# A change to a kernel

A Trainium2 kernel in Tile. Each change is traced through the code before it is run; then its result is given, and at the end why.

## The inputs

The reference program's inputs, by name, type and shape:

~~~text
x: float32 [8, 512, 512]
ctx_2048: float32 [8, 64, 512]
mask_BxS2_ik0: int32 [8, 64]
g_xattn: float32 [1]
g_ffn: float32 [1]
L0_xattn_Wq: float32 [512, 512]
L0_xattn_bq: float32 [512]
L0_xattn_Wk: float32 [512, 512]
L0_xattn_bk: float32 [512]
L0_xattn_Wv: float32 [512, 512]
L0_xattn_bv: float32 [512]
L0_xattn_Wo: float32 [512, 512]
L0_xattn_bo: float32 [512]
L0_xattn_ln_gamma: float32 [512]
L0_xattn_ln_beta: float32 [512]
L0_xattn_residual_scale: float32 []
L0_ffn_gate_w: float32 [2048, 512]
L0_ffn_gate_b: float32 [2048]
L0_ffn_val_w: float32 [2048, 512]
L0_ffn_val_b: float32 [2048]
L0_ffn_out_w: float32 [512, 2048]
L0_ffn_out_b: float32 [512]
~~~

## The kernel

This version passes the check below. Parts that the changes do not touch are left out, as marked.

~~~python
import math
from contextlib import ExitStack
import concourse.bass as bass
import concourse.tile as tile
from concourse import mybir
from concourse.masks import make_identity
from concourse._compat import with_exitstack
F32 = mybir.dt.float32
BF16 = mybir.dt.bfloat16
I32 = mybir.dt.int32
U8 = mybir.dt.uint8
AF = mybir.ActivationFunctionType
ALU = mybir.AluOpType
AX = mybir.AxisListType
P = 128
FLT_MAX = 3.4028234663852886e38
LIM = 1.0e4
EPS = 1e-5
RES_SCALE_MAX = 0.3
MAGIC = 12582912.0
QMAX = 127.0
@with_exitstack
def common_path(
# ... lines 24 to 42 left out
    gate_w: bass.AP,
    val_w: bass.AP,
    gv_rows: bass.AP,
    out_w: bass.AP,
    out_b: bass.AP,
    out: bass.AP,
):
    nc = tc.nc
    NT, D = x.shape
    T, B = mask.shape
    S = NT // B
    F = gate_w.shape[1]
    NH = 16
    HD = D // NH
    DC = D // P
    FC = F // P
    ST = S // P
    CT = B * T // P
    NW = 512
    ROWS = 32
    rsqrt_hd = 1.0 / max(math.sqrt(HD), 1e-8)
    assert D == NW and HD == 32 and T == 64 and DC == 4 and ST == 4 and F == 4 * NW
    const = ctx.enter_context(tc.tile_pool(name="const", bufs=1))
    xpool = ctx.enter_context(tc.tile_pool(name="xpool", bufs=1))
    work = ctx.enter_context(tc.tile_pool(name="work", bufs=1))
    psum = ctx.enter_context(tc.tile_pool(name="psum", bufs=4, space=bass.MemoryType.PSUM))
    psum4 = ctx.enter_context(tc.tile_pool(name="psum4", bufs=4, space=bass.MemoryType.PSUM))
    def bank(dtype=F32):
        return psum.tile([P, NW if dtype == F32 else 2 * NW], dtype, tag="bank", name="bank")
    def bcast(vec, dst):
        nc.sync.dma_start(out=dst, in_=vec.partition_broadcast(P))
    ident = const.tile([P, P], F32, name="ident")
    make_identity(nc, ident)
    ident16 = const.tile([P, P], BF16, name="ident16")
    nc.vector.tensor_copy(ident16, ident)
    ones = const.tile([P, P], F32, name="ones")
    nc.gpsimd.memset(ones, 1.0)
    mhalf = const.tile([P, ST], F32, name="mhalf")
    nc.gpsimd.memset(mhalf, -0.5)
    magic = const.tile([P, 1], F32, name="magic")
    nc.gpsimd.memset(magic, MAGIC)
    nmagic = const.tile([P, 1], F32, name="nmagic")
    nc.gpsimd.memset(nmagic, -MAGIC)
    kp = const.tile([P, DC, B, 2, T], F32, name="kp")
    vtok = const.tile([P, CT, D], F32, name="vtok")
    vp = []
    for i in range(2):
        v = const.tile([P, NH // 2, 2, HD + 1], F32, name=f"vp{i}")
# ... lines 91 to 95 left out
    kvp = kv.enter_context(tc.tile_pool(name="kv", bufs=1, side="right"))
    cT_in = kvp.tile([P, DC, B * T], F32, name="cT_in")
    wk_sb = kvp.tile([P, DC, D], F32, name="wk_sb")
    wv_sb = kvp.tile([P, DC, D], F32, name="wv_sb")
# ... lines 100 to 102 left out
    bk_sb = const.tile([P, DC], F32, name="bk_sb")
    nc.sync.dma_start(out=bk_sb, in_=bk)
    xt = {}
    def load_x(b):
        for t in range(b * ST, (b + 1) * ST):
            xt[t] = xpool.tile([P, D], F32, tag="x", name="x", bufs=16)
            nc.sync.dma_start(out=xt[t], in_=x[t * P : (t + 1) * P, :])
    load_x(0)
    nc.sync.dma_start(out=wv_sb, in_=wv.rearrange("(c p) o -> p c o", p=P))
    bv_bc = kvp.tile([P, D], F32, name="bv_bc")
    bcast(bv, bv_bc)
    wq_sb = const.tile([P, DC, D], F32, name="wq_sb")
    nc.sync.dma_start(out=wq_sb, in_=wq.rearrange("(c p) o -> p c o", p=P))
    bq_sb = const.tile([P, DC], F32, name="bq_sb")
    nc.sync.dma_start(out=bq_sb, in_=bq)
    mask_i = const.tile([P, B], I32, name="mask_i")
    for hh in range(2):
        nc.sync.dma_start(out=mask_i[hh * T : (hh + 1) * T, :], in_=mask)
    scal = const.tile([P, 3], F32, name="scal")
    for i, v in enumerate((g_xattn, g_ffn, rs_in)):
        bcast(v, scal[:, i : i + 1])
    gam_bc = const.tile([P, D], F32, name="gam_bc")
    bcast(ln_gamma, gam_bc)
    bet_bc = const.tile([P, D], F32, name="bet_bc")
    bcast(ln_beta, bet_bc)
    bo_bc = const.tile([P, D], F32, name="bo_bc")
    bcast(bo, bo_bc)
    wo_sb = const.tile([P, DC, D], F32, name="wo_sb")
    ob_bc = const.tile([P, D], F32, name="ob_bc")
    esc = const.tile([P, B], F32, name="esc")
    esh = const.tile([P, B], F32, name="esh")
    attend_f = const.tile([P, B], F32, name="attend_f")
    most = const.tile([P, B], F32, name="most")
    par = const.tile([P, 2], F32, name="par")
# ... lines 137 to 142 left out
    bkp = const.tile([P, 2, DC], F32, name="bkp")
    for q in range(2):
        nc.vector.tensor_scalar(bkp[:, q, :], bk_sb, par[:, q : q + 1], None, ALU.mult)
    def constants():
        nc.vector.tensor_copy(attend_f, mask_i)
        nc.vector.tensor_scalar(attend_f, attend_f, 0.5, None, ALU.is_gt)
        nc.vector.tensor_scalar(esc, attend_f, rsqrt_hd, None, ALU.mult)
        nc.vector.tensor_scalar(esh, attend_f, 50.0, -50.0, ALU.mult, ALU.add)
        nc.scalar.activation(tg, scal[:, 0:2], AF.Tanh)
        nc.vector.tensor_scalar(rs[:, 0:1], scal[:, 2:3], 0.0, RES_SCALE_MAX, ALU.max, ALU.min)
        nc.vector.tensor_tensor(rs[:, 1:2], rs[:, 0:1], rs[:, 0:1], ALU.mult)
        nc.vector.tensor_scalar(gam_bc, gam_bc, tg[:, 0:1], None, ALU.mult)
        nc.vector.tensor_scalar(bet_bc, bet_bc, tg[:, 0:1], None, ALU.mult)
    def sum_bounds():
        ps = bank()
        nc.tensor.matmul(ps[:, 0:B], ones, attend_f, start=True, stop=True)
        nc.vector.tensor_scalar(most, ps[:, 0:B], 0.5, 1e21, ALU.is_lt, ALU.mult)
        nc.vector.tensor_scalar(most, most, 1e9, None, ALU.add)
    tg = const.tile([P, 2], F32, name="tg")
    rs = const.tile([P, 2], F32, name="rs")
    mvall = const.tile([P, B * ST, 2], F32, name="mvall")
    ksum = const.tile([P, 2 * DC], F32, name="ksum")
    nok = const.tile([P, B], F32, name="nok")
    def rsqrt(dst, var, n=1):
        nc.vector.tensor_scalar(dst, var, EPS, None, ALU.add)
        nc.gpsimd.tensor_tensor(dst, dst, mhalf[:, :n], ALU.pow)
    st_ = {}
    def ln1_stats(b):
        mv = work.tile([P, ST, 2], F32, tag="ln1_mv", name="ln1_mv", bufs=2)
        for t in range(ST):
            st = work.tile([P, 6], F32, tag="ln1_st", name="ln1_st", bufs=2)
            nc.vector.bn_stats(st, xt[b * ST + t])
            nc.vector.bn_aggr(mv[:, t, :], st)
        rstd = work.tile([P, ST], F32, tag="ln1_r", name="ln1_r", bufs=2)
        rsqrt(rstd, mv[:, :, 1], ST)
        st_[b, "ln1"] = mv, rstd
    def ln1(b, t):
        mv, rstd = st_[b, "ln1"]
        if t == 0:
            st_[b, "hT"] = work.tile([P, DC, S], F32, tag="hT", name="hT")
        src = xt[b * ST + t]
        hs = work.tile([P, D], F32, tag="hs", name="hs", bufs=2)
        nc.vector.tensor_scalar(
            hs, src, mv[:, t, 0:1], rstd[:, t : t + 1], ALU.subtract, ALU.mult
        )
        nc.gpsimd.tensor_tensor(src, src, bet_bc, ALU.add)
        ps = bank()
        for c in range(DC):
            nc.tensor.transpose(ps[:, c * P : (c + 1) * P], hs[:, c * P : (c + 1) * P], ident)
        nc.scalar.copy(
            st_[b, "hT"][:, :, t * P : (t + 1) * P], ps.rearrange("p (c t) -> p c t", c=DC)
        )
    def queries(b, o):
        hT = st_[b, "hT"]
        ps = bank()
        for c in range(DC):
            nc.tensor.matmul(
                ps, wq_sb[:, c, o * P : (o + 1) * P], hT[:, c, :],
                start=(c == 0), stop=(c == DC - 1),
            )
        qT = work.tile([P, S], F32, tag="qT", name="qT", bufs=2)
        nc.scalar.activation(qT, ps, AF.Identity, bias=bq_sb[:, o : o + 1])
        st_[b, "qT", o] = qT
    def pair_up(b):
        src = vtok[(b % 2) * T : (b % 2 + 1) * T, b // 2, :].rearrange(
            "p (n h d) -> p n h d", h=2, d=HD
        )
        for hh in range(2):
            nc.gpsimd.tensor_copy(vp[b % 2][hh * T : (hh + 1) * T, :, hh, 0:HD], src[:, :, hh, :])
    def scores(b, o):
        qT = st_[b, "qT", o]
        pr = work.tile([P, 2, S], F32, tag="prob", name="prob", bufs=2)
        both = bank(), bank()
        for j, ps in enumerate(both):
            rows = slice(j * 2 * HD, (j + 1) * 2 * HD)
            nc.tensor.matmul(
                ps, kp[rows, o, b, :, :].rearrange("p q t -> p (q t)"), qT[rows, :],
                start=True, stop=True,
            )
        for j, ps in enumerate(both):
# ... lines 223 to 226 left out
    def values(b, o):
        pr = st_[b, "pr", o]
        if o == 0:
            st_[b, "rden"] = work.tile([P, DC, 2, 2, 4], F32, tag="rden", name="rden", bufs=2)
        ctok = work.tile([P, ST, P], F32, tag="ctok", name="ctok", bufs=2)
        for half in range(2):
            ps = bank()
            pc = ps[:, : 4 * 2 * (HD + 1)].rearrange("p (t n d) -> p t n d", t=2, d=HD + 1)
            for i in range(2):
                t = half * 2 + i
                for j in range(2):
                    nc.tensor.matmul(
                        pc[:, i, 2 * j : 2 * j + 2, :],
                        pr[:, j, t * P : (t + 1) * P],
                        vp[b % 2][:, 2 * o + j, :, :],
                        start=True, stop=True,
                    )
            rden = st_[b, "rden"][:, o, half, :, :].unsqueeze(3)
# ... lines 245 to 252 left out
    def ctx_T(b, o):
        ctok = st_[b, "ctok", o]
        cT = work.tile([P, S], F32, tag="cT", name="cT", bufs=DC)
        ps = bank()
        for t in range(ST):
            nc.tensor.transpose(ps[:, t * P : (t + 1) * P], ctok[:, t, :], ident)
        nc.scalar.copy(cT, ps)
        st_[b, "cT", o] = cT
    def check_sums(b):
        r = st_[b, "rden"].rearrange("p o h t n -> p (o h t n)")
        ok = work.tile([P, DC * 2 * 2 * 4], F32, tag="ok", name="ok", bufs=1)
        nc.vector.tensor_scalar(ok, r, most[:, b : b + 1], None, ALU.is_le)
        nc.vector.scalar_tensor_tensor(
            ok, r, 2e-22, ok, ALU.is_ge, ALU.mult, accum_out=nok[:, b : b + 1]
        )
    def project_out(b, t):
# ... lines 269 to 275 left out
        d = work.tile([P, D], F32, tag="d", name="d", bufs=4)
        nc.vector.tensor_tensor(d, ps, bo_bc, ALU.add)
        st = work.tile([P, 6], F32, tag="lnd_st", name="lnd_st", bufs=2)
# ... lines 279 to 282 left out
    def add_delta(b):
        a = work.tile([P, ST], F32, tag="lnd_a", name="lnd_a", bufs=2)
        nc.vector.tensor_scalar(
            a, mvall[:, b * ST : (b + 1) * ST, 1], rs[:, 1:2], None, ALU.mult
        )
        rsqrt(a, a, ST)
        nc.vector.tensor_scalar(a, a, rs[:, 0:1], None, ALU.mult)
        for t in range(ST):
            xs = xt[b * ST + t]
            nc.vector.scalar_tensor_tensor(
                xs, st_[b, "d", t], a[:, t : t + 1], xs, ALU.mult, ALU.add
            )
    def verdict():
        chk = work.tile([P, 4], F32, tag="chk", name="chk")
        ok = work.tile([P, B], F32, tag="chk_n", name="chk_n")
        nc.vector.tensor_scalar(ok, nok, DC * 16 - 0.5, None, ALU.is_gt)
        nc.vector.tensor_reduce(chk[:, 0:1], ok, AX.X, ALU.min)
        for i, t in enumerate((mvall.rearrange("p t s -> p (t s)"), ksum)):
            fin = work.tile([P, t.shape[1]], F32, tag=f"fin{i}", name=f"fin{i}")
# ... lines 302 to 305 left out
        ps = bank()
        nc.tensor.matmul(ps[:, 0:1], ones, chk[:, 3:4], start=True, stop=True)
        nc.vector.tensor_copy(bad, ps[:, 0:1])
    FP8 = mybir.dt.float8e4
    weights = {}
    gw = const.tile([P, 3], F32, name="gw")
    unit = const.tile([P, 3], F32, name="unit")
    for name, chunks in (("gate", DC), ("val", DC), ("out", FC)):
        weights[name] = const.tile([P, chunks, F * DC // chunks], FP8, name=f"{name}_tern")
    def ternary_load(name, w, chunks):
        per = chunks // DC
        part = []
        for q in range(DC):
            raw = stage.tile([P, F], F32, tag="wraw", name="wraw", bufs=DC)
            nc.sync.dma_start(
                out=raw.rearrange("p (c n) -> p c n", c=per),
                in_=w[q * per * P : (q + 1) * per * P, :].rearrange("(c p) n -> p c n", p=P),
            )
            part.append(raw)
        acc = stage.tile([P, DC], F32, tag="acc", name="acc", bufs=2)
        half = stage.tile([P, 3], F32, tag="half", name="half", bufs=2)
        st_[name] = part, half, acc
    def magnitude(name, q):
        part, _, acc = st_[name]
        junk = stage.tile([P, F], BF16, tag="wneg", name="junk", bufs=2)
        nc.scalar.activation(junk, part[q], AF.Abs, accum_out=acc[:, q : q + 1])
    def mean(i, name):
        _, half, acc = st_[name]
        tot = stage.tile([P, 1], F32, tag="tot", name="tot", bufs=2)
        nc.vector.tensor_reduce(tot, acc, AX.X, ALU.add)
        ps = bank()
        nc.tensor.matmul(ps[:, 0:1], ones, tot, start=True, stop=True)
        g = gw[:, i : i + 1]
        nc.vector.tensor_scalar(g, ps[:, 0:1], 1.0 / (F * D), 1e-5, ALU.mult, ALU.max)
        nc.vector.tensor_scalar(half[:, 0:1], g, 0.5, None, ALU.mult)
        nc.vector.tensor_scalar(half[:, 1:2], g, -0.5, None, ALU.mult)
        nc.vector.reciprocal(half[:, 2:3], g)
    def ternary(name, q, rounded):
        part, half, _ = st_[name]
        flat = weights[name].rearrange("p c n -> p (c n)").rearrange("p (q m) -> p q m", q=DC)
        if rounded:
            w = part[q]
            nc.scalar.activation(w, w, AF.Identity, scale=half[:, 2:3], bias=magic)
            nc.vector.tensor_scalar(w, w, MAGIC - 1.0, MAGIC + 1.0, ALU.max, ALU.min)
            nc.scalar.activation(
                flat[:, q, :], w, AF.Identity, bias=nmagic, saturate=False
            )
            return
        neg = stage.tile([P, F], BF16, tag="wneg", name="wneg", bufs=2)
        nc.vector.tensor_scalar(neg, part[q], half[:, 1:2], None, ALU.is_lt)
        nc.vector.scalar_tensor_tensor(
            flat[:, q, :], part[q], half[:, 0:1], neg, ALU.is_gt, ALU.subtract, saturate=False
        )
    brow = const.tile([4 * ROWS, 2, NW], BF16, name="brow")
    def bias_rows():
        bt = stage.tile([P, 2 * NW], F32, tag="wraw", name="bt", bufs=DC)
        nc.sync.dma_start(out=bt, in_=gv_rows)
        rg = stage.tile([P, 1], F32, tag="rg", name="rg")
        m3 = stage.tile([P, 3], F32, tag="m3", name="m3")
        for r in range(4):
            rows = slice(r * ROWS, (r + 1) * ROWS)
            nc.vector.reciprocal(rg[rows, :], gw[rows, r % 2 : r % 2 + 1])
        for i in range(3):
            nc.vector.tensor_reduce(
                m3[:, i : i + 1],
                ident.rearrange("p (r k) -> p r k", k=ROWS)[:, :, i : i + 7 : 3],
                AX.XY, ALU.add,
            )
        nc.vector.tensor_scalar(bt, bt, rg, None, ALU.mult)
        flat = brow.rearrange("p j n -> p (j n)")
        for i in range(3):
            bp = stage.tile([P, 2 * NW], BF16, tag="wneg", name="bp", bufs=2)
            nc.vector.tensor_copy(bp, bt)
            if i < 2:
                nc.vector.tensor_tensor(bt, bt, bp, ALU.subtract)
            if i == 0:
                nc.vector.tensor_scalar(flat, bp, m3[:, 0:1], None, ALU.mult)
            else:
                nc.vector.scalar_tensor_tensor(
                    flat, bp, m3[:, i : i + 1], flat, ALU.mult, ALU.add
                )
    U = []
    for i in range(2):
        u = const.tile([P, ST, P], BF16, name=f"U{i}")
        nc.gpsimd.memset(u, 0.0)
        U.append(u)
    def ffn_stats(b):
        mv = fp.tile([P, ST, 2], F32, tag="ln2_mv", name="ln2_mv", bufs=2)
        for i in range(ST):
            st = fp.tile([P, 6], F32, tag="ln2_st", name="ln2_st", bufs=2)
            nc.vector.bn_stats(st, xt[b * ST + i])
            nc.vector.bn_aggr(mv[:, i, :], st)
        rstd = fp.tile([P, ST], F32, tag="ln2_r", name="ln2_r", bufs=2)
        rsqrt(rstd, mv[:, :, 1], ST)
        gx = fp.tile([P, ST], F32, tag="x_g", name="x_g", bufs=2)
        h2s = []
        for i in range(ST):
            xs = xt[b * ST + i]
            h2 = fp.tile([P, D], F32, tag="h2", name="h2", bufs=ST)
            nc.vector.tensor_scalar(
                h2, xs, mv[:, i, 0:1], rstd[:, i : i + 1], ALU.subtract, ALU.mult
            )
            nc.gpsimd.tensor_tensor(xs, xs, ob_bc, ALU.add)
            nc.vector.tensor_reduce(
                gx[:, i : i + 1], h2, AX.X, ALU.max, apply_absolute_value=True
            )
            h2s.append(h2)
        nc.vector.tensor_scalar(gx, gx, 1e-5, 1.0 / QMAX, ALU.max, ALU.mult)
        s = fp.tile([P, ST], F32, tag="x_s", name="x_s", bufs=2)
        nc.vector.reciprocal(s, gx)
        sgv = fp.tile([P, 2, ST], F32, tag="sgv", name="sgv", bufs=2)
        for i in range(2):
            nc.vector.tensor_scalar(sgv[:, i, :], gx, unit[:, i : i + 1], None, ALU.mult)
        ub = fp.tile([P, ST, 3], BF16, tag="ub", name="ub", bufs=2)
        ur = fp.tile([P, ST], F32, tag="ur", name="ur", bufs=2)
        nc.vector.tensor_copy(ub[:, :, 0], s)
        nc.vector.tensor_tensor(ur, s, ub[:, :, 0], ALU.subtract)
        nc.vector.tensor_copy(ub[:, :, 1], ur)
        nc.vector.tensor_tensor(ub[:, :, 2], ur, ub[:, :, 1], ALU.subtract)
        u = U[b % 2]
        for r in range(4):
            nc.gpsimd.tensor_copy(
                u[:, :, r * ROWS : r * ROWS + 9].rearrange("p g (j i) -> p g j i", i=3),
                ub.unsqueeze(3).to_broadcast([P, ST, 3, 3]),
            )
        st_[b, "in"] = h2s, s, sgv, u
    def ffn_in(b, i):
        h2s, s, sgv, u = st_[b, "in"]
        h2 = h2s[i]
        nc.vector.tensor_scalar(h2, h2, s[:, i : i + 1], MAGIC, ALU.mult, ALU.add)
        xq = fp.tile([P, D], BF16, tag="xq", name="xq", bufs=2)
        nc.vector.tensor_scalar(xq, h2, MAGIC, None, ALU.subtract)
        ps = bank(BF16)
        for c in range(DC):
            nc.tensor.transpose(ps[:, c * P : (c + 1) * P], xq[:, c * P : (c + 1) * P], ident16)
        nc.tensor.transpose(ps[:, D : D + P], u[:, i, :], ident16)
        xqT = fp.tile([P, DC + 1, P], BF16, tag="xqT", name="xqT", bufs=2)
        nc.scalar.copy(xqT.rearrange("p c t -> p (c t)"), ps[:, : D + P])
        st_[b, "xqT", i] = xqT
        st_[b, "h", i] = None
    def ffn_mid(b, i, jj):
        xqT, sgv = st_[b, "xqT", i], st_[b, "in"][2]
        if jj == 0:
            st_[b, "h", i] = fp.tile([P, F], F32, tag="h", name="h", bufs=2)
        h = st_[b, "h", i]
        four = [psum4.tile([P, NW], F32, tag="four", name="four") for _ in range(4)]
        for r, ps in enumerate(four):
            rows = slice(r * ROWS, (r + 1) * ROWS)
            nc.tensor.matmul(ps, xqT[rows, DC, :], brow[rows, jj, :], start=True, stop=False)
        for r, ps in enumerate(four):
            cols = slice((2 * jj + r // 2) * NW, (2 * jj + r // 2 + 1) * NW)
            w = weights["val" if r % 2 else "gate"]
            for c in range(DC):
                nc.tensor.matmul(
                    ps, xqT[:, c, :], w[:, c, cols], start=False, stop=(c == DC - 1)
                )
        for k in range(2):
            cols = slice((2 * jj + k) * NW, (2 * jj + k + 1) * NW)
            gate = fp.tile([P, NW], F32, tag="gate", name="gate", bufs=3)
            nc.scalar.activation(gate, four[2 * k], AF.Silu, scale=sgv[:, 0, i : i + 1])
            nc.vector.scalar_tensor_tensor(
                h[:, cols], four[2 * k + 1], sgv[:, 1, i : i + 1], gate, ALU.mult, ALU.mult
            )
    def ffn_quant(b, i):
        h = st_[b, "h", i]
        gx = fp.tile([P, 1], F32, tag="h_g", name="h_g", bufs=4)
        nc.vector.tensor_reduce(gx, h, AX.X, ALU.max, apply_absolute_value=True)
        nc.vector.tensor_scalar(gx, gx, 1e-5, 1.0 / QMAX, ALU.max, ALU.mult)
        s = fp.tile([P, 1], F32, tag="h_s", name="h_s", bufs=4)
        nc.vector.reciprocal(s, gx)
        so = fp.tile([P, 1], F32, tag="so", name="so", bufs=4)
        nc.gpsimd.tensor_tensor(so, gx, unit[:, 2:3], ALU.mult)
        hqs = []
        for half in range(2):
            cols = slice(half * F // 2, (half + 1) * F // 2)
            hq = fp.tile([P, F // 2], BF16, tag="hq", name="hq", bufs=2)
            nc.scalar.activation(h[:, cols], h[:, cols], AF.Identity, scale=s, bias=magic)
            nc.vector.tensor_scalar(hq, h[:, cols], MAGIC, None, ALU.subtract)
            hqs.append(hq)
        st_[b, "hq", i] = hqs
        st_[b, "so", i] = so
    def ffn_T(b, i, half):
        hq = st_[b, "hq", i][half]
        per = FC // 2
        ps = bank(BF16)
        for c in range(per):
            nc.tensor.transpose(ps[:, c * P : (c + 1) * P], hq[:, c * P : (c + 1) * P], ident16)
        hqT = fp.tile([P, per, P], BF16, tag="hqT", name="hqT", bufs=2)
        nc.scalar.copy(hqT.rearrange("p c t -> p (c t)"), ps)
        st_[b, "hqT", i, half] = hqT
    def ffn_out(b, i):
        t = b * ST + i
        ps = bank()
        for c in range(FC):
            hqT = st_[b, "hqT", i, c // (FC // 2)]
            nc.tensor.matmul(
                ps, hqT[:, c % (FC // 2), :], weights["out"][:, c, :],
                start=(c == 0), stop=(c == FC - 1),
            )
        o = fp.tile([P, D], F32, tag="o", name="o", bufs=2)
        nc.vector.scalar_tensor_tensor(o, ps, st_[b, "so", i], xt[t], ALU.mult, ALU.add)
        nc.sync.dma_start(out=out[t * P : (t + 1) * P, :], in_=o)
    ln1_stats(0)
    kbanks = [bank() for _ in range(DC)]
    for c in range(DC):
        for o in range(DC):
            nc.tensor.matmul(
                kbanks[o], wk_sb[:, c, o * P : (o + 1) * P], cT_in[:, c, :],
                start=(c == 0), stop=(c == DC - 1),
            )
    for o in range(DC):
        for q in range(2):
            nc.scalar.activation(
                kp[:, o, :, q, :], kbanks[o].rearrange("p (b t) -> p b t", t=T), AF.Identity,
                scale=par[:, q : q + 1], bias=bkp[:, q, o : o + 1],
                accum_out=ksum[:, 2 * o + q : 2 * o + q + 1],
            )
    constants()
    for t in range(ST):
        ln1(0, t)
    for t in range(CT):
        ps = bank()
        for c in range(DC):
            nc.tensor.matmul(
                ps, cT_in[:, c, t * P : (t + 1) * P], wv_sb[:, c, :],
                start=(c == 0), stop=(c == DC - 1),
            )
        nc.vector.tensor_tensor(vtok[:, t, :], ps, bv_bc, ALU.add)
    kv.close()
    staging = ExitStack()
    stage = staging.enter_context(tc.tile_pool(name="stage", bufs=1, side="right"))
    pair_up(0)
    ternary_load("gate", gate_w, DC)
    nc.sync.dma_start(out=wo_sb, in_=wo.rearrange("(c p) o -> p c o", p=P))
    bcast(out_b, ob_bc)
    load_x(1)
    tiles = [(f, i) for f in range(B) for i in range(ST)]
    done = {"in": 0, "mid": 0, "out": 0}
    def feed_in():
        if done["in"] < len(tiles):
            ffn_in(*tiles[done["in"]])
            done["in"] += 1
    def feed(step):
        n = done["mid"]
        if step % 2 == 0:
            ffn_mid(*tiles[n], step // 2)
            return
        if n:
            ffn_T(*tiles[n - 1], step // 2)
        if step == 3:
            if n:
                ffn_out(*tiles[n - 1])
            ffn_quant(*tiles[n])
            done["mid"] += 1
    for b in range(B):
        if b > 1:
            ffn_stats(b - 2)
        if b:
            pair_up(b)
        if 0 < b < B - 1:
            load_x(b + 1)
        queries(b, 0)
        for o in range(DC):
            fed = (b == 2 and o > 1) or (b > 2 and o != 1)
            scores(b, o)
            if fed:
                feed(0)
            values(b, o)
            if o + 1 < DC:
                queries(b, o + 1)
            if fed:
                feed(1)
                feed(2)
            if b > 1 and o:
                feed_in()
            ctx_T(b, o)
            if fed:
                feed(3)
            if b == 0:
                magnitude("gate", o)
            if b == 1:
                ternary("val", o, o % 2 == 1)
        if b == 0:
            mean(0, "gate")
            sum_bounds()
            ternary_load("val", val_w, DC)
        if b == 1:
            ternary_load("out", out_w, FC)
        check_sums(b)
        if b + 1 < B:
            ln1_stats(b + 1)
        for t in range(ST):
            project_out(b, t)
            if b > 1:
                feed(t)
            if b + 1 < B:
                ln1(b + 1, t)
            if b == 0:
                ternary("gate", t, False)
                magnitude("val", t)
            if b == 1:
                magnitude("out", t)
        add_delta(b)
        if b == 0:
            mean(1, "val")
            nc.vector.tensor_scalar(ob_bc, ob_bc, tg[:, 1:2], None, ALU.mult)
        if b == 1:
            bias_rows()
            mean(2, "out")
            for q in range(DC):
                ternary("out", q, q % 2 == 1)
            nc.vector.tensor_copy(unit, gw)
            nc.vector.tensor_scalar(unit[:, 2:3], unit[:, 2:3], tg[:, 1:2], None, ALU.mult)
            staging.close()
            fp = ctx.enter_context(tc.tile_pool(name="fp", bufs=1, side="right"))
        if b > 1:
            feed_in()
        if b == B - 1:
            verdict()
    ffn_stats(B - 2)
    while done["mid"] < len(tiles):
        if tiles[done["mid"]] == (B - 2, 0):
            ffn_stats(B - 1)
        feed(0)
        feed_in()
        for step in range(1, 4):
            feed(step)
    for half in range(2):
        ffn_T(B - 1, ST - 1, half)
    ffn_out(B - 1, ST - 1)
@with_exitstack
def general_path(
    ctx: ExitStack,
    tc: tile.TileContext,
    x: bass.AP,
    cx: bass.AP,
    mask: bass.AP,
    g_xattn: bass.AP,
    g_ffn: bass.AP,
    rs_in: bass.AP,
    wq: bass.AP,
    wk: bass.AP,
    wv: bass.AP,
    wo: bass.AP,
    bq: bass.AP,
    bk: bass.AP,
    bv: bass.AP,
    bo: bass.AP,
    ln_gamma: bass.AP,
    ln_beta: bass.AP,
    gate_w: bass.AP,
    gate_b: bass.AP,
    val_w: bass.AP,
    val_b: bass.AP,
    out_w: bass.AP,
    out_b: bass.AP,
    out: bass.AP,
):
    nc = tc.nc
    NT, D = x.shape
    T, B = mask.shape
    S = NT // B
    F = gate_b.shape[0]
    NH = 16
    HD = D // NH
    DC = D // P
    FC = F // P
    ST = S // P
    NTILE = NT // P
    CT = B * T // P
    NW = 512
    rsqrt_hd = 1.0 / max(math.sqrt(HD), 1e-8)
    bound = 50.0 / rsqrt_hd
    assert D == NW and HD == 32 and T == 64 and DC == 4 and ST == 4
    const = ctx.enter_context(tc.tile_pool(name="const", bufs=1))
    wtern = ctx.enter_context(tc.tile_pool(name="wtern", bufs=1))
    x_lo = ctx.enter_context(tc.tile_pool(name="x_lo", bufs=1))
    psum = ctx.enter_context(tc.tile_pool(name="psum", bufs=8, space=bass.MemoryType.PSUM))
    def bank(dtype=F32):
        return psum.tile([P, NW if dtype == F32 else 2 * NW], dtype, tag="bank", name="bank")
    def bcast(vec, dst):
        nc.sync.dma_start(out=dst, in_=vec.partition_broadcast(P))
    ident = const.tile([P, P], F32, name="ident")
    make_identity(nc, ident)
    ident16 = const.tile([P, P], BF16, name="ident16")
    nc.vector.tensor_copy(ident16, ident)
    ones = const.tile([P, P], F32, name="ones")
    nc.gpsimd.memset(ones, 1.0)
    mhalf = const.tile([P, ST], F32, name="mhalf")
    nc.gpsimd.memset(mhalf, -0.5)
    N_LO = 3
    xt = [
        x_lo.tile([P, D], F32, tag=f"x{i}", name=f"x{i}") for i in range(N_LO * ST)
    ]
    def load_x(b):
        for t in range(b * ST, (b + 1) * ST):
            nc.sync.dma_start(out=xt[t], in_=x[t * P : (t + 1) * P, :])
    def rsqrt(dst, var, n=1):
        nc.vector.tensor_scalar(dst, var, EPS, None, ALU.add)
        nc.gpsimd.tensor_tensor(dst, dst, mhalf[:, :n], ALU.pow)
    def nan_to_num(dst, src, pool):
        neg = pool.tile([P, D], F32, tag="clean_neg", name="clean_neg")
        fin = pool.tile([P, D], U8, tag="clean_fin", name="clean_fin")
        nc.vector.tensor_scalar(dst, src, FLT_MAX, LIM, ALU.is_gt, ALU.mult)
        nc.vector.tensor_scalar(neg, src, -FLT_MAX, -LIM, ALU.is_lt, ALU.mult)
        nc.vector.tensor_tensor(dst, dst, neg, ALU.add)
        nc.vector.tensor_scalar(fin, src, 0.0, 0.0, ALU.mult, ALU.is_equal)
        nc.vector.copy_predicated(dst, fin, src)
    attn = ExitStack()
    apool = attn.enter_context(tc.tile_pool(name="apool", bufs=1))
    work = attn.enter_context(tc.tile_pool(name="work", bufs=1))
    kT = apool.tile([P, DC, B * T], F32, name="kT")
    vtok = apool.tile([P, CT, D], F32, name="vtok")
    kp = apool.tile([P, DC, 2 * T], F32, name="kp")
    vp = apool.tile([P, NH // 2, 2, HD + 1], F32, name="vp")
    nc.gpsimd.memset(kp, 0.0)
    nc.gpsimd.memset(vp, 0.0)
    for hh in range(2):
        nc.gpsimd.memset(vp[hh * T : (hh + 1) * T, :, hh, HD : HD + 1], 1.0 + 1e-8)
    kv = ExitStack()
    kvp = kv.enter_context(tc.tile_pool(name="kv", bufs=1, side="right"))
    craw = kvp.tile([P, CT, D], F32, name="craw")
    nc.sync.dma_start(out=craw, in_=cx.rearrange("(c p) d -> p c d", p=P))
    wk_sb = kvp.tile([P, DC, D], F32, name="wk_sb")
    nc.sync.dma_start(out=wk_sb, in_=wk.rearrange("(c p) o -> p c o", p=P))
    load_x(0)
    wq_sb = apool.tile([P, DC, D], F32, name="wq_sb")
    nc.sync.dma_start(out=wq_sb, in_=wq.rearrange("(c p) o -> p c o", p=P))
    bq_sb = apool.tile([P, DC], F32, name="bq_sb")
    nc.sync.dma_start(out=bq_sb, in_=bq)
    bk_sb = apool.tile([P, DC], F32, name="bk_sb")
    nc.sync.dma_start(out=bk_sb, in_=bk)
    mask_i = apool.tile([P, B], I32, name="mask_i")
    for hh in range(2):
        nc.sync.dma_start(out=mask_i[hh * T : (hh + 1) * T, :], in_=mask)
    bv_bc = kvp.tile([P, D], F32, name="bv_bc")
    bcast(bv, bv_bc)
    wv_sb = kvp.tile([P, DC, D], F32, name="wv_sb")
    nc.sync.dma_start(out=wv_sb, in_=wv.rearrange("(c p) o -> p c o", p=P))
    scal = const.tile([P, 3], F32, name="scal")
    for i, v in enumerate((g_xattn, g_ffn, rs_in)):
        bcast(v, scal[:, i : i + 1])
    bo_bc = apool.tile([P, D], F32, name="bo_bc")
    bcast(bo, bo_bc)
    gam_bc = apool.tile([P, D], F32, name="gam_bc")
    bcast(ln_gamma, gam_bc)
    bet_bc = apool.tile([P, D], F32, name="bet_bc")
    bcast(ln_beta, bet_bc)
    wo_sb = apool.tile([P, DC, D], F32, name="wo_sb")
    nc.sync.dma_start(out=wo_sb, in_=wo.rearrange("(c p) o -> p c o", p=P))
    hi = apool.tile([P, B], F32, name="hi")
    nc.vector.tensor_copy(hi, mask_i)
    nc.vector.tensor_scalar(hi, hi, 0.5, 2.0 * bound, ALU.is_gt, ALU.mult)
    nc.vector.tensor_scalar(hi, hi, -bound, None, ALU.add)
    tg = const.tile([P, 2], F32, name="tg")
    nc.scalar.activation(tg, scal[:, 0:2], AF.Tanh)
    rs = const.tile([P, 2], F32, name="rs")
    nc.vector.tensor_scalar(rs[:, 0:1], scal[:, 2:3], 0.0, RES_SCALE_MAX, ALU.max, ALU.min)
    nc.vector.tensor_tensor(rs[:, 1:2], rs[:, 0:1], rs[:, 0:1], ALU.mult)
    nc.vector.tensor_scalar(gam_bc, gam_bc, tg[:, 0:1], None, ALU.mult)
    nc.vector.tensor_scalar(bet_bc, bet_bc, tg[:, 0:1], None, ALU.mult)
    def layernorm_stats(src, tag):
        st = work.tile([P, 6], F32, tag=f"{tag}_st", name=f"{tag}_st", bufs=2)
        nc.vector.bn_stats(st, src)
        mv = work.tile([P, 2], F32, tag=f"{tag}_mv", name=f"{tag}_mv", bufs=6)
        nc.vector.bn_aggr(mv, st)
        return mv
    def ln1(b):
        hT = work.tile([P, DC, S], F32, tag="T8", name="hT")
        for t in range(ST):
            src = xt[b * ST + t]
            mv = layernorm_stats(src, "ln1")
            rstd = work.tile([P, 1], F32, tag="ln1_r", name="ln1_r", bufs=4)
            rsqrt(rstd, mv[:, 1:2])
            hs = work.tile([P, D], F32, tag="hs", name="hs", bufs=2)
            nc.vector.tensor_scalar(hs, src, mv[:, 0:1], rstd, ALU.subtract, ALU.mult)
            nc.gpsimd.tensor_tensor(src, src, bet_bc, ALU.add)
            ps = bank()
            for c in range(DC):
                nc.tensor.transpose(ps[:, c * P : (c + 1) * P], hs[:, c * P : (c + 1) * P], ident)
            nc.scalar.copy(
                hT[:, :, t * P : (t + 1) * P], ps.rearrange("p (c t) -> p c t", c=DC)
            )
        return hT
    def queries(hT):
        qT = work.tile([P, DC, S], F32, tag="qT", name="qT")
        for o in range(DC):
            ps = bank()
            for c in range(DC):
                nc.tensor.matmul(
                    ps, wq_sb[:, c, o * P : (o + 1) * P], hT[:, c, :],
                    start=(c == 0), stop=(c == DC - 1),
                )
            raw = work.tile([P, S], F32, tag="raw", name="q_raw", bufs=2)
            nc.scalar.activation(raw, ps, AF.Identity, bias=bq_sb[:, o : o + 1])
            nan_to_num(qT[:, o, :], raw, work)
        return qT
    def pair_up(b):
        for h in range(P // HD):
            rows = slice(h * HD, (h + 1) * HD)
            nc.gpsimd.tensor_copy(
                kp[rows, :, (h % 2) * T : (h % 2 + 1) * T], kT[rows, :, b * T : (b + 1) * T]
            )
        src = vtok[(b % 2) * T : (b % 2 + 1) * T, b // 2, :].rearrange(
            "p (n h d) -> p n h d", h=2, d=HD
        )
        for hh in range(2):
            nc.scalar.copy(vp[hh * T : (hh + 1) * T, :, hh, 0:HD], src[:, :, hh, :])
    def attend(b, qT):
        ctok = work.tile([P, ST, D], F32, tag="ctok", name="ctok")
        for o in range(DC):
            pr = work.tile([P, 2, S], F32, tag="prob", name="prob", bufs=2)
            for j in range(2):
                rows = slice(j * 2 * HD, (j + 1) * 2 * HD)
                ps = bank()
                nc.tensor.matmul(ps, kp[rows, o, :], qT[rows, o, :], start=True, stop=True)
                sc = work.tile([P, S], F32, tag="sc", name="sc", bufs=2)
                nc.vector.tensor_scalar(sc, ps, -bound, hi[:, b : b + 1], ALU.max, ALU.min)
                nc.scalar.activation(pr[:, j, :], sc, AF.Exp, scale=rsqrt_hd)
            for half in range(2):
                ps = bank()
                pc = ps[:, : 4 * 2 * (HD + 1)].rearrange("p (t n d) -> p t n d", t=2, d=HD + 1)
                for i in range(2):
                    t = half * 2 + i
                    for j in range(2):
                        nc.tensor.matmul(
                            pc[:, i, 2 * j : 2 * j + 2, :],
                            pr[:, j, t * P : (t + 1) * P],
                            vp[:, 2 * o + j, :, :],
                            start=True, stop=True,
                        )
                rden = work.tile([P, 2, 4, 1], F32, tag="rden", name="rden", bufs=3)
# ... lines 838 to 847 left out
    def ctx_T(ctok):
        cT = work.tile([P, DC, S], F32, tag="T8", name="cT")
        for t in range(ST):
            ps = bank()
            for c in range(DC):
                nc.tensor.transpose(
                    ps[:, c * P : (c + 1) * P], ctok[:, t, c * P : (c + 1) * P], ident
                )
            nc.scalar.copy(
                cT[:, :, t * P : (t + 1) * P], ps.rearrange("p (c t) -> p c t", c=DC)
            )
        return cT
    def project_out(b, cT):
        for t in range(ST):
# ... lines 862 to 867 left out
            raw = work.tile([P, D], F32, tag="raw", name="d_raw", bufs=2)
            nc.vector.tensor_tensor(raw, ps, bo_bc, ALU.add)
            d = work.tile([P, D], F32, tag="d", name="d", bufs=2)
            nan_to_num(d, raw, work)
            mv = layernorm_stats(d, "lnd")
            a = work.tile([P, 1], F32, tag="lnd_a", name="lnd_a", bufs=4)
# ... lines 874 to 880 left out
    gw = const.tile([P, 3], F32, name="gw")
    def ternary(i, name, w, chunks):
        dst = wtern.tile([P, chunks, F * DC // chunks], BF16, name=f"{name}_tern")
        weights[name] = dst
        per = chunks // DC
        flat = dst.rearrange("p c n -> p (c n)").rearrange("p (q m) -> p q m", q=DC)
        part = []
        acc = stage.tile([P, DC], F32, tag="acc", name="acc", bufs=2)
        for q in range(DC):
            raw = stage.tile([P, F], F32, tag="wraw", name="wraw", bufs=DC)
            nc.sync.dma_start(
                out=raw.rearrange("p (c n) -> p c n", c=per),
                in_=w[q * per * P : (q + 1) * per * P, :].rearrange("(c p) n -> p c n", p=P),
            )
            nc.scalar.activation(flat[:, q, :], raw, AF.Abs, accum_out=acc[:, q : q + 1])
            part.append(raw)
        tot = stage.tile([P, 1], F32, tag="tot", name="tot", bufs=2)
        nc.vector.tensor_reduce(tot, acc, AX.X, ALU.add)
        ps = bank()
        nc.tensor.matmul(ps[:, 0:1], ones, tot, start=True, stop=True)
        g = gw[:, i : i + 1]
        nc.vector.tensor_scalar(g, ps[:, 0:1], 1.0 / (F * D), 1e-5, ALU.mult, ALU.max)
        half = stage.tile([P, 2], F32, tag="half", name="half", bufs=2)
        nc.vector.tensor_scalar(half[:, 0:1], g, 0.5, None, ALU.mult)
        nc.vector.tensor_scalar(half[:, 1:2], g, -0.5, None, ALU.mult)
        for q in range(DC):
            neg = stage.tile([P, F], BF16, tag="wneg", name="wneg", bufs=1)
            nc.vector.tensor_scalar(neg, part[q], half[:, 1:2], None, ALU.is_lt)
            nc.vector.scalar_tensor_tensor(
                flat[:, q, :], part[q], half[:, 0:1], neg, ALU.is_gt, ALU.subtract
            )
    cat = kvp.tile([P, CT, D], F32, name="cat")
    for c in range(CT):
        nan_to_num(cat[:, c, :], craw[:, c, :], kvp)
    cT = work.tile([P, DC, B * T], F32, tag="T8", name="cxT")
# ... lines 916 to 920 left out
    for o in range(DC):
# ... lines 922 to 927 left out
        raw = work.tile([P, D], F32, tag="raw", name="k_raw", bufs=2)
        nc.scalar.activation(raw, ps, AF.Identity, bias=bk_sb[:, o : o + 1])
        nan_to_num(kT[:, o, :], raw, work)
    for t in range(CT):
# ... lines 932 to 937 left out
        raw = work.tile([P, D], F32, tag="raw", name="v_raw", bufs=2)
# ... lines 939 to 942 left out
    stage = staging.enter_context(tc.tile_pool(name="stage", bufs=1, side="right"))
    for b in range(B):
        if b == N_LO - 1:
            staging.close()
            x_hi = ctx.enter_context(tc.tile_pool(name="x_hi", bufs=1, side="right"))
            for i in range(N_LO * ST, NTILE):
                xt.append(x_hi.tile([P, D], F32, tag=f"x{i}", name=f"x{i}"))
# ... lines 950 to 955 left out
        if b == 0:
            ternary(0, "gate", gate_w, DC)
        ctok = attend(b, qT)
        if b == 0:
            ternary(1, "val", val_w, DC)
        cT = ctx_T(ctok)
        project_out(b, cT)
        if b == 1:
            ternary(2, "out", out_w, FC)
        if b + 1 < B:
            hT = ln1(b + 1)
    attn.close()
    fp = ctx.enter_context(tc.tile_pool(name="fp", bufs=1))
    gb_bc = fp.tile([P, F], F32, name="gb_bc")
    bcast(gate_b, gb_bc)
    vb_bc = fp.tile([P, F], F32, name="vb_bc")
    bcast(val_b, vb_bc)
    ob_bc = fp.tile([P, D], F32, name="ob_bc")
    bcast(out_b, ob_bc)
    nc.vector.tensor_scalar(ob_bc, ob_bc, tg[:, 1:2], None, ALU.mult)
    unit = fp.tile([P, 3], F32, name="unit")
    nc.vector.tensor_scalar(unit, gw, 1.0 / QMAX, None, ALU.mult)
    nc.vector.tensor_scalar(unit[:, 2:3], unit[:, 2:3], tg[:, 1:2], None, ALU.mult)
    wg, wv_t, wo_t = weights["gate"], weights["val"], weights["out"]
    def scale_of(src, tag):
        gx = fp.tile([P, 1], F32, tag=f"{tag}_g", name=f"{tag}_g", bufs=4)
        nc.vector.tensor_reduce(gx, src, AX.X, ALU.max, apply_absolute_value=True)
        nc.vector.tensor_scalar(gx, gx, 1e-5, None, ALU.max)
        s = fp.tile([P, 1], F32, tag=f"{tag}_s", name=f"{tag}_s", bufs=4)
        nc.vector.reciprocal(s, gx)
        nc.vector.tensor_scalar(s, s, QMAX, None, ALU.mult)
        return gx, s
    def ffn_in(t):
        xs = xt[t]
        st = fp.tile([P, 6], F32, tag="ln2_st", name="ln2_st", bufs=2)
        nc.vector.bn_stats(st, xs)
        mv = fp.tile([P, 2], F32, tag="ln2_mv", name="ln2_mv", bufs=2)
        nc.vector.bn_aggr(mv, st)
        rstd = fp.tile([P, 1], F32, tag="ln2_r", name="ln2_r", bufs=2)
        rsqrt(rstd, mv[:, 1:2])
        h2 = fp.tile([P, D], F32, tag="h2", name="h2", bufs=2)
# ... lines 997 to 999 left out
        sgv = fp.tile([P, 2], F32, tag="sgv", name="sgv", bufs=4)
        nc.vector.tensor_scalar(sgv, unit[:, 0:2], gx, None, ALU.mult)
        nc.vector.tensor_scalar(h2, h2, s, MAGIC, ALU.mult, ALU.add)
        xq = fp.tile([P, D], BF16, tag="xq", name="xq", bufs=2)
# ... lines 1004 to 1007 left out
        xqT = fp.tile([P, DC, P], BF16, tag="xqT", name="xqT", bufs=3)
        nc.scalar.copy(xqT.rearrange("p c t -> p (c t)"), ps[:, :D])
        return xqT, sgv
    def ffn_mid(xqT, sgv):
        h = fp.tile([P, F], F32, tag="h", name="h", bufs=3)
        for j in range(F // NW):
# ... lines 1014 to 1024 left out
            val = fp.tile([P, NW], F32, tag="val", name="val", bufs=4)
            nc.vector.scalar_tensor_tensor(
                val, pv, sgv[:, 1:2], vb_bc[:, cols], ALU.mult, ALU.add
            )
            nc.gpsimd.tensor_tensor(h[:, cols], h[:, cols], val, ALU.mult)
        gx, s = scale_of(h, "h")
        so = fp.tile([P, 1], F32, tag="so", name="so", bufs=4)
        nc.vector.tensor_scalar(so, gx, unit[:, 2:3], None, ALU.mult)
        nc.gpsimd.tensor_scalar(h, h, s, MAGIC, ALU.mult, ALU.add)
        hq = fp.tile([P, F], BF16, tag="hq", name="hq", bufs=3)
        nc.vector.tensor_scalar(hq, h, MAGIC, None, ALU.subtract)
        return hq, so
    def ffn_out(t, hq, so):
        hqT = fp.tile([P, FC, P], BF16, tag="hqT", name="hqT", bufs=2)
        per = 2 * NW // P
        for q in range(FC // per):
            ps = bank(BF16)
            for i in range(per):
                c = q * per + i
                nc.tensor.transpose(
                    ps[:, i * P : (i + 1) * P], hq[:, c * P : (c + 1) * P], ident16
                )
            nc.scalar.copy(
                hqT[:, q * per : (q + 1) * per, :].rearrange("p c t -> p (c t)"), ps
            )
        ps = bank()
        for c in range(FC):
            nc.tensor.matmul(ps, hqT[:, c, :], wo_t[:, c, :], start=(c == 0), stop=(c == FC - 1))
        o = fp.tile([P, D], F32, tag="o", name="o", bufs=3)
        nc.vector.scalar_tensor_tensor(o, ps, so, xt[t], ALU.mult, ALU.add)
        nc.sync.dma_start(out=out[t * P : (t + 1) * P, :], in_=o)
# ... lines 1056 to 1065 left out
def flamingo_gated_block(
    tc: tile.TileContext, cx, gate_b, val_b,
    cxT, gv_rows,
    **aps,
):
    nc = tc.nc
    with tc.tile_pool(name="flag", bufs=1) as flag:
        bad = flag.tile([P, 1], I32, name="bad")
        common_path(tc, bad, cxT=cxT, gv_rows=gv_rows, **aps)
        v = nc.values_load(bad[0:1, 0:1], min_val=0, max_val=P)
        with tc.If(v > 0):
            general_path(tc, cx=cx, gate_b=gate_b, val_b=val_b, **aps)
# ... lines 1078 to 1082 left out
):
# ... lines 1084 to 1087 left out
    B, S, D = x.shape
    def laid(a, shape=None):
        a = np.asarray(a)
        return np.ascontiguousarray(a if shape is None else a.reshape(shape))
    def chunked(a):
        return np.ascontiguousarray(np.asarray(a).reshape(-1, P).T)
    def turned(a):
        return np.ascontiguousarray(np.asarray(a).T)
    def rows_of(*biases):
        rows = np.zeros((2, len(biases), 32, 2, 512), np.float32)
        for v, b in enumerate(biases):
            rows[:, v, :9] = np.asarray(b).reshape(2, 2, 512).transpose(1, 0, 2)[:, None]
        return rows.reshape(P, 2 * 512)
    args = {
# ... lines 1102 to 1120 left out
        "gate_b": laid(L0_ffn_gate_b),
        "val_w": turned(L0_ffn_val_w),
        "val_b": laid(L0_ffn_val_b),
        "out_w": turned(L0_ffn_out_w),
        "out_b": laid(L0_ffn_out_b),
    }
    nc = bacc.Bacc("TRN2", target_bir_lowering=False, num_devices=1)
    arrays, aps = {}, {}
    for name, a in args.items():
        arrays[f"in_{name}"] = a
        aps[name] = nc.dram_tensor(
            f"in_{name}", a.shape, mybir.dt.from_np(a.dtype), kind="ExternalInput"
        ).ap()
    aps["out"] = nc.dram_tensor("out_x", (B * S, D), F32, kind="ExternalOutput").ap()
# ... lines 1135 to 1139 left out
~~~

## The check

Each version is built for the chip and then run in the instruction-level simulator with its race detector on. The run must end, and the outputs must be finite and agree with the reference within bounds. A version can fail by a data race, a semaphore race, a deadlock, NaN or inf, wrong values, a read of memory that it has not written, or a refusal by the build. The simulator fills memory that was never written with NaN and refuses most reads of bytes that still belong to an earlier tile. Tile gives a tile its slot at its first write; tiles of one tag take their slots in the order in which the code first writes them, while other ready work may be reordered; a deadlock over slots is found when the kernel is built.

## Change 1, to the kernel above

~~~diff
--- before.py
+++ after.py
@@ -557,6 +557,25 @@
                 ffn_out(*tiles[n - 1])
             ffn_quant(*tiles[n])
             done["mid"] += 1
+    def weights_step(b, step):
+        for call in {
+            (0, 0): [(magnitude, "gate", 0), (magnitude, "gate", 1)],
+            (0, 1): [(magnitude, "gate", 2), (magnitude, "gate", 3), (mean, 0, "gate")],
+            (0, 2): [(ternary, "gate", 0, False), (ternary, "gate", 1, False)],
+            (0, 3): [(ternary, "gate", 2, False), (ternary, "gate", 3, False)],
+            (0, 4): [(ternary_load, "val", val_w, DC)],
+            (0, 6): [(magnitude, "val", 0), (magnitude, "val", 1)],
+            (0, 7): [(magnitude, "val", 2), (magnitude, "val", 3)],
+            (1, 0): [(mean, 1, "val"), (ternary, "val", 0, False), (ternary, "val", 1, True)],
+            (1, 1): [(ternary, "val", 2, False), (ternary, "val", 3, True)],
+            (1, 2): [(ternary_load, "out", out_w, FC), (bias_rows,)],
+            (1, 3): [(magnitude, "out", 0), (magnitude, "out", 1)],
+            (1, 4): [(magnitude, "out", 2), (magnitude, "out", 3)],
+            (1, 5): [(mean, 2, "out"), (ternary, "out", 0, False)],
+            (1, 6): [(ternary, "out", 1, True)],
+            (1, 7): [(ternary, "out", 2, False), (ternary, "out", 3, True)],
+        }.get((b, step), []):
+            call[0](*call[1:])
     for b in range(B):
         if b > 1:
             ffn_stats(b - 2)
@@ -581,16 +600,9 @@
             ctx_T(b, o)
             if fed:
                 feed(3)
-            if b == 0:
-                magnitude("gate", o)
-            if b == 1:
-                ternary("val", o, o % 2 == 1)
+            weights_step(b, o)
         if b == 0:
-            mean(0, "gate")
             sum_bounds()
-            ternary_load("val", val_w, DC)
-        if b == 1:
-            ternary_load("out", out_w, FC)
         check_sums(b)
         if b + 1 < B:
             ln1_stats(b + 1)
@@ -600,20 +612,11 @@
                 feed(t)
             if b + 1 < B:
                 ln1(b + 1, t)
-            if b == 0:
-                ternary("gate", t, False)
-                magnitude("val", t)
-            if b == 1:
-                magnitude("out", t)
+            weights_step(b, DC + t)
         add_delta(b)
         if b == 0:
-            mean(1, "val")
             nc.vector.tensor_scalar(ob_bc, ob_bc, tg[:, 1:2], None, ALU.mult)
         if b == 1:
-            bias_rows()
-            mean(2, "out")
-            for q in range(DC):
-                ternary("out", q, q % 2 == 1)
             nc.vector.tensor_copy(unit, gw)
             nc.vector.tensor_scalar(unit[:, 2:3], unit[:, 2:3], tg[:, 1:2], None, ALU.mult)
             staging.close()
~~~

### Trace

1. Diff inventory.
 - Hunk 1 adds `weights_step(b, step)`, a table from (b, step) to calls of `magnitude`, `mean`, `ternary`, `ternary_load` and `bias_rows`. No callee body changes. Tags touched: `wraw` (bufs=DC=4), `wneg` (bufs=2), `acc`, `half` and `tot` (bufs=2), `rg`, `m3`, and PSUM tag `bank` through `mean`.
 - Hunk 2 replaces the per-o `magnitude("gate", o)` and `ternary("val", o, ...)` with `weights_step(b, o)`. It removes `mean(0, "gate")`, `ternary_load("val", ...)` and `ternary_load("out", ...)` from after the o loop.
 - Hunk 3 replaces the per-t gate ternary and val/out magnitudes with `weights_step(b, DC + t)`, and removes `mean(1, "val")`, `bias_rows()`, `mean(2, "out")` and the four `ternary("out", ...)` calls from after `add_delta`.

2. Is every old call still made once? Gate: magnitudes 0..3 at (0,0) and (0,1), mean at (0,1), ternary 0..3 at (0,2) and (0,3). Val: load (0,4), magnitudes (0,6) and (0,7), mean (1,0), ternary (1,0) and (1,1) with flags False, True, False, True, the old `o % 2 == 1`. Out: load (1,2), magnitudes (1,3) and (1,4), mean (1,5), ternary (1,5) to (1,7) with the same flags. `bias_rows` is at (1,2). Steps (0,5) and b>1 give an empty list. `(bias_rows,)` unpacks to a call with no arguments. The set is complete; only the order differs.

3. Are values written before they are read? `st_["val"]` is set at (0,4) and used from (0,6). `st_["out"]` is set at (1,2) and used from (1,3). `bias_rows` reads `gw[rows, r % 2 : r % 2 + 1]`, columns 0 and 1, written by the means at (0,1) and (1,0). `unit` copies `gw` after (1,7), when column 2 is written. `brow` is first read by `ffn_mid` in b=2. No unwritten read appears.

4. PSUM tag `bank`, 4 slots. `mean` takes one bank and drains it with `nc.vector.tensor_scalar(g, ps[:, 0:1], ...)`. It is now called after `ctx_T`, which drains its own bank through `nc.scalar.copy(cT, ps)`. None of the visible users around it holds a bank while waiting for `mean`'s result. Part of `scores` is left out, but its two banks come before the call. This place closes on that drain.

5. Tags `acc` and `half`, 2 slots each, three tiles each. The out `acc` is first written by the magnitude at (1,3), after the gate `acc` was last read in the mean at (0,1). The out `half` is written at (1,5); the gate `half` was last read at (0,3). Each third tile finds a released slot as far as these tags go.

6. Tag `wraw`, 4 slots, in first-write order: gate 0..3, val 0..3, out 0..3, then `bt`. The gate tiles are last read by `ternary("gate", 3, False)` at (0,3), so val at (0,4) can follow. The val tiles are last read at (1,1), so out at (1,2) can follow. At (1,2) `ternary_load("out", out_w, FC)` first writes four tiles, filling all 4 slots. Then `bias_rows` asks for `bt = stage.tile([P, 2 * NW], F32, tag="wraw", name="bt", bufs=DC)`, written by `nc.sync.dma_start(out=bt, in_=gv_rows)`. That is a fifth live tile of the tag, so `bt` needs one of out 0..3 released.

7. What releases an out tile? Its last access is in `ternary("out", q, ...)`. For q = 0 and 2 this reads `half[:, 1:2]` and `half[:, 0:1]`; for q = 1 and 3 it reads `half[:, 2:3]`. All three columns come from `mean(2, "out")`. That mean begins with `nc.vector.tensor_reduce(tot, acc, AX.X, ALU.add)` over all four columns of `acc`, which come from `magnitude("out", 0..3)`. So no out tile can go before all four magnitudes have run.

8. What does a magnitude need? `junk = stage.tile([P, F], BF16, tag="wneg", name="junk", bufs=2)`, first written by the Abs activation. Order of tag `wneg` from b=1 on: neg val 0 (1,0), neg val 2 (1,1), bp 0, bp 1, bp 2 (1,2), junk out 0, 1 (1,3), junk out 2, 3 (1,4), neg out 0, neg out 2. The three bp tiles come before every out junk, and first writes of one tag follow code order. Hence `magnitude("out", 0)` cannot be placed before bp 2 is first written.

9. What does bp need? `nc.vector.tensor_copy(bp, bt)` reads `bt` after its DMA and after `nc.vector.tensor_scalar(bt, bt, rg, None, ALU.mult)`. So bp 0 waits for `bt`, `bt` waits for an out slot, an out slot waits for the out ternary, that waits for mean 2, that waits for the out magnitudes, and those wait for bp 2. The chain closes on itself.

10. Can reordering break the ring? Other ready work may move, but every link is either a data read or first-write order within one tag. A second `wneg` slot does not help, since junk may not be taken ahead of bp. The DMA on the sync queue is not ready without a slot.

11. Why did the earlier order not ring? There `bias_rows()` also came after the out load, so `bt` was also the fifth live tile. But `magnitude("out", t)` came before it, so the junk tiles preceded the bp tiles. `mean(2)` takes no `wneg` tile, and `ternary("out", 1, True)` takes the `rounded` branch, which allocates no `neg`. Out 1 could thus be consumed and its slot freed before bp, with `bt` taking it. In the new order even the rounded branch is shut, because it needs `half` and thereby the magnitudes behind bp. The difference is real, not an artefact of the count.

12. Remaining places. `staging.close()` still follows (1,7), so no stage tile is touched after it. No tile shape or pool changes, so no space or operand question is new. The engines and operands of all moved instructions are as before. The move of `ternary_load("val", ...)` to (0,4) has a clean release from (0,3) and forms no ring: the val junks follow the gate negs, which depend only on gate data.

13. Weighing: the one fault is the ring at (1,2), spanning tags `wraw` and `wneg`. It holds on every schedule, and a slot deadlock is found when the kernel is built, before any value is computed. The forecast is a deadlock at build, with `bt` waiting for a `wraw` slot that only the later out magnitudes can lead to releasing.

Verdict before the run: it deadlocks (chance of passing: 3 in 100).

### Result

The version deadlocked.

~~~text
DeadlockException: Deadlock detected!
Tile x_1680 (needed by I-1681, InstDMACopy from kernel.py::109) is waiting for a slot of tag 'x' (without tag= or offset=, a tile's tag is its name) of pool 'xpool' (bufs=16); all of that tag's slots are held by x_1017, x_1019, x_1021, x_1023, x_115, x_117, x_119, x_121, x_302, x_304, x_306, x_308, x_617, x_619, x_621, x_623.
Tile bt_771 (needed by I-772, InstDMACopy from kernel.py::362) is waiting for a slot of tag 'wraw' of pool 'stage' (bufs=4); all of that tag's slots are held by wraw_761, wraw_763, wraw_765, wraw_767.
Tile hs_1455 (needed by I-1456, InstTensorScalarPtr from kernel.py::185) is waiting for a slot of tag 'hs' (without tag= or offset=, a tile's tag is its name) of pool 'work' (bufs=2); all of that tag's slots are held by hs_913, hs_936.
If the tiles on a line above must be live at the same time, raise bufs= for their tag or give some of them another tag.
  line 1138, in kernel: with tile.TileContext(nc) as tc:
~~~

## Trying a fix

Steps 6 to 9 found this fault: `bt_771` waits on `wraw` slots held by the out tiles `wraw_761`, `wraw_763`, `wraw_765` and `wraw_767`. Step (1, 2) must call `bias_rows` before the out load; its inputs are already written there.

~~~diff
--- before.py
+++ after.py
@@ -569,5 +569,5 @@
             (1, 0): [(mean, 1, "val"), (ternary, "val", 0, False), (ternary, "val", 1, True)],
             (1, 1): [(ternary, "val", 2, False), (ternary, "val", 3, True)],
-            (1, 2): [(ternary_load, "out", out_w, FC), (bias_rows,)],
+            (1, 2): [(bias_rows,), (ternary_load, "out", out_w, FC)],
             (1, 3): [(magnitude, "out", 0), (magnitude, "out", 1)],
             (1, 4): [(magnitude, "out", 2), (magnitude, "out", 3)],
~~~

`bt` takes the slot of a val tile, whose last reads are at (1,0) and (1,1). Three out tiles take the other val slots, and the fourth takes the slot of `bt` after the last `bp` copy. The order within `wneg` stays the same and now waits only on earlier work. Space and values are unchanged. The `x` and `hs` waits should go with the ring; a hidden second fault is the remaining risk. Chance of passing: 93 in 100.

The patched version passed the check.

The build and run now pass, not on a chip. The ring is cured and each call stays at its step. The run does not show which slots were taken. The fourth out load waits for the last read of `bt`.

"must call `bias_rows` before the out load" is too strong: before the change it passed after the load, with the out magnitudes ahead of it.

## Why change 1 failed

The deciding rule, that tiles of one tag are first written in code order, comes from the check's description. The message shows the slot wait of `bt` but not tag `wneg`; that half of the ring comes from the code.

Before the change, `magnitude("out", t)` ran ahead of `bias_rows()`, and `ternary("out", 1, True)`, which takes no `wneg` tile, could free a slot for `bt`.

On a chip. The build stops while the instructions are being ordered, so no program exists and nothing reaches a chip.

The trace in hindsight. The forecast was right. Step 9 decided it, following `bt` through the out ternary, `mean(2, "out")`, the magnitudes and back to `bp`.

Step 4 is incomplete: the `ctx_T` that it names is the last user of tag `bank` before the means at (0, 1) and (1, 0), but `mean(2, "out")` at (1, 5) follows `project_out` and `ln1(b + 1, t)` through `weights_step(b, DC + t)`. The verdict does not rest on it.

The result settles step 10's question whether reordering could break the ring. Step 10's "every link is either a data read or first-write order within one tag" leaves out the slot wait of `bt`, which is neither, though its last sentence names it; the ring stands. The patched version, with one pair of calls swapped, passed, so no second fault lay behind the ring for this check.

To carry over. When calls that share bounded pool tags are reordered, write out the first-write order of each tag and follow what frees the slot each extra tile needs; a ring can cross two tags, as `wraw` and `wneg` do here.
